# A change to a kernel

A Trainium2 kernel in raw Bass. Each change is traced through the code before it is run; then its result is given, and at the end why.

## The inputs

The reference program's inputs, by name, type and shape:

~~~text
x: float32 [3125, 64]
src: int32 [100000]
dst: int32 [100000]
edge_attr_64: float32 [100000, 64]
L0_gnn_Wq: float32 [64, 256]
L0_gnn_Wk: float32 [64, 256]
L0_gnn_Wv: float32 [64, 256]
L0_gnn_Wo: float32 [256, 64]
L0_gnn_gamma: float32 [64]
L0_gnn_beta: float32 [64]
L1_gnn_W0: float32 [3, 64, 64]
L1_gnn_b0: float32 [64]
L1_gnn_W1: float32 [3, 64, 64]
L1_gnn_b1: float32 [64]
L2_gnn_W1: float32 [64, 128]
L2_gnn_b1: float32 [128]
L2_gnn_ln_g: float32 [128]
L2_gnn_ln_b: float32 [128]
L2_gnn_W2: float32 [128, 64]
L2_gnn_b2: float32 [64]
L2_gnn_eps: float32 [1]
L3_gnn_fc_w: float32 [64, 64]
L3_gnn_attn_w: float32 [1, 128]
~~~

## The kernel

This version passes the check below. Parts that the changes do not touch are left out, as marked.

~~~python
from contextlib import ExitStack
import numpy as np
import concourse.bass as bass
import concourse.mybir as mybir
F32 = mybir.dt.float32
BF16 = mybir.dt.bfloat16
I32 = mybir.dt.int32
I16 = mybir.dt.int16
ALU = mybir.AluOpType
ACT = mybir.ActivationFunctionType
AX = mybir.AxisListType
P = 128
# ... lines 13 to 16 left out
NB = -(-N // P)
NP = NB * P
LAST = N - (NB - 1) * P
TP = 125
T = 8
GE = TP * T
G = E // GE
W = 40
NPW = NP + W
SP3 = 3
KW = SP3 * W
KEYS = NB * W
MAXWIN = -(-N // W)
IC = 62
assert P * IC > G * MAXWIN and G * GE == E and KEYS <= 1024
# ... lines 32 to 37 left out
class Own:
    def __init__(self, eng, sem, base=0):
        self.eng, self.sem, self.base, self.n = eng, sem, base, 0
    def did(self, ins):
        ins.then_inc(self.sem, 1)
        self.n += 1
        return self.n
    def settle(self, step=None):
        self.eng.wait_ge(self.sem, self.base + (step or self.n))
    def step(self, ins):
        self.did(ins)
        self.settle()
def over(ap, shape):
    return ap.unsqueeze(2).to_broadcast(shape)
def norm_steps(nc, own, src, out, tmp, st, width, relu, act_turn):
# ... lines 53 to 55 left out
    own.step(nc.vector.tensor_scalar(st[:, 1, 0:b], st[:, 0, 0:b], 1.0 / width, None, ALU.mult))
    own.step(nc.vector.tensor_tensor(out, src, over(st[:, 1, 0:b], full), ALU.subtract))
    own.step(nc.vector.tensor_tensor(tmp, out, out, ALU.mult))
    own.step(nc.vector.tensor_reduce(st[:, 0, 0:b], tmp, AX.X, ALU.add))
    own.step(nc.vector.tensor_scalar(st[:, 1, 0:b], st[:, 0, 0:b], 1.0 / width, EPS, ALU.mult, ALU.add))
    own.step(nc.vector.reciprocal(st[:, 2, 0:b], st[:, 1, 0:b]))
    act_turn()
    own.step(nc.vector.tensor_tensor(tmp, out, over(st[:, 3, 0:b], full), ALU.mult))
# ... lines 64 to 67 left out
def prepare(nc, I, S, sb, sem):
# ... lines 69 to 79 left out
    dg = carve(GE, I32)
    ramp = carve(KEYS, I32)
# ... lines 82 to 100 left out
    edges = carve(G * 3 * T).rearrange("p (g k t) -> p g k t", g=G, k=3)
    assert at[0] <= NB * NP
    q = {n: sem("p_" + n) for n in (
        "x", "src", "dst", "dgrp", "w", "const", "own", "ownp", "var", "root", "wdone", "wtp", "wt", "mk", "mkc",
        "tile", "nw", "cum", "items", "h", "htp", "ht", "r", "hi", "rem", "mid", "lo", "stored", "pads", "edges")}
    with nc.Block() as block:
        @block.sync
        def _(sp):
# ... lines 109 to 111 left out
            sp.dma_start(dg[0:G, :], I["dst"].rearrange("(g e) -> g e", g=G)).then_inc(q["dgrp"], 16)
            sp.dma_start(srcI[0:TP, :].rearrange("p (g t) -> p g t", t=T),
                         I["src"].rearrange("(g p t) -> p g t", p=TP, t=T)).then_inc(q["src"], 16)
            sp.dma_start(dstI[0:TP, :].rearrange("p (g t) -> p g t", t=T),
                         I["dst"].rearrange("(g p t) -> p g t", p=TP, t=T)).then_inc(q["dst"], 16)
# ... lines 117 to 119 left out
            sp.wait_ge(q["items"], 1)
            sp.dma_start(S.items.rearrange("(p c) k -> p (c k)", p=P), item.rearrange("p c k -> p (c k)")).then_inc(q["stored"], 16)
# ... lines 122 to 124 left out
            sp.wait_ge(q["lo"], NB)
            sp.dma_start(S.r3[0:NP].rearrange("(b p) s c -> p b (s c)", p=P), R3.rearrange("p b s c -> p b (s c)")).then_inc(q["stored"], 16)
            sp.wait_ge(q["edges"], 1)
            sp.dma_start(S.edges.rearrange("g p k t -> p g (k t)"), edges[0:TP].rearrange("p g k t -> p g (k t)")).then_inc(q["stored"], 16)
            sp.wait_ge(q["stored"], 80)
        @block.gpsimd
        def _(g):
            own = Own(g, q["ownp"])
            own.did(g.memset(S.ident[:, :], 0.0))
            own.did(g.memset(tri, 1.0))
            own.did(g.memset(shift, 0.0))
            g.iota(ramp, pattern=[[1, KEYS]], base=0, channel_multiplier=0).then_inc(q["const"], 1)
            g.iota(ibase, pattern=[[1, IC]], base=0, channel_multiplier=IC).then_inc(q["const"], 1)
            g.iota(w40, pattern=[[W, MAXWIN]], base=W, channel_multiplier=0).then_inc(q["const"], 1)
            g.iota(S.third[:, :], pattern=[[0, 1]], base=0, channel_multiplier=171).then_inc(q["const"], 1)
            own.settle()
            g.affine_select(out=S.ident[:, :], in_=S.ident[:, :], compare_op=ALU.not_equal, fill=1.0, base=0,
                            pattern=[[-1, P]], channel_multiplier=1).then_inc(q["const"], 1)
            g.affine_select(out=tri, in_=tri, compare_op=ALU.is_ge, fill=0.0, base=0,
                            pattern=[[1, P]], channel_multiplier=-1).then_inc(q["const"], 1)
            own.step(g.affine_select(out=shift, in_=shift, compare_op=ALU.not_equal, fill=1.0, base=-1,
                                     pattern=[[-1, P]], channel_multiplier=1))
            own.step(g.affine_select(out=shift, in_=shift, compare_op=ALU.not_equal, fill=-1.0, base=0,
# ... lines 148 to 152 left out
        def _(v):
            own = Own(v, q["own"])
# ... lines 155 to 157 left out
            own.did(v.memset(zero, 0.0))
            own.did(v.memset(S.hpT[:, :], 0.0))
            v.wait_ge(q["const"], 7)
            own.did(v.tensor_copy(S.ramp[:, :], ramp))
            own.did(v.tensor_copy(S.identb[:, :], S.ident[:, :]))
            own.step(v.tensor_scalar(S.third[:, :], S.third[:, :], 9, None, ALU.logical_shift_right))
            own.did(v.tensor_copy(S.thirdf[:, :], S.third[:, :]))
            v.wait_ge(q["dgrp"], 16)
            own.did(v.tensor_reduce(gm[0:G, 0:1], dg[0:G, :], AX.X, ALU.max))
            own.step(v.tensor_reduce(gm[0:G, 1:2], dg[0:G, :], AX.X, ALU.min))
            own.step(v.tensor_tensor(gm[0:G, 2:3], gm[0:G, 0:1], gm[0:G, 1:2], ALU.subtract))
# ... lines 169 to 171 left out
            v.tensor_copy(nwB[0:G, :], gm[0:G, 4:5].to_broadcast([G, P])).then_inc(q["nw"], 1)
            v.wait_ge(q["cum"], 1)
            own.step(v.tensor_tensor(gm[0:G, 5:6], S.bank[1][0:G, 0:1], gm[0:G, 4:5], ALU.subtract))
            own.step(v.scalar_tensor_tensor(gm[0:G, 6:7], gm[0:G, 5:6], -float(W), gm[0:G, 1:2], ALU.mult, ALU.add))
            v.tensor_copy(dB[0:G, :], gm[0:G, 6:7].to_broadcast([G, P])).then_inc(q["nw"], 1)
            own.did(v.tensor_copy(ends[:, 0:G], S.bank[0][:, 0:G]))
            v.wait_ge(q["cum"], 2)
            own.step(v.tensor_copy(jumps[:, 0:G + 1], S.bank[2][:, 0:G + 1]))
            own.did(v.tensor_copy(S.count[:, 0:1], ends[0:1, G - 1:G]))
            own.step(v.scalar_tensor_tensor(jumps[:, G - 1:G], ends[:, G - 1:G], -float(W), jumps[:, G - 1:G], ALU.mult, ALU.add))
            own.step(v.tensor_scalar(jumps[:, G - 1:G], jumps[:, G - 1:G], float(NP - W), None, ALU.add))
# ... lines 183 to 186 left out
            own.step(v.tensor_tensor(past, over(ifl, full), ends[:, 0:G].unsqueeze(1).to_broadcast(full), ALU.is_ge))
            own.step(v.tensor_reduce(gi, past, AX.X, ALU.add))
            own.step(v.tensor_tensor(moved, past, jumps[:, 0:G].unsqueeze(1).to_broadcast(full), ALU.mult))
            own.step(v.tensor_reduce(bi, moved, AX.X, ALU.add))
            own.did(v.tensor_scalar(item[:, :, 0], gi, float(G - 1), None, ALU.min))
            own.step(v.tensor_scalar(bi, bi, jumps[:, G:G + 1], None, ALU.add))
            v.scalar_tensor_tensor(item[:, :, 1], ifl, float(W), bi, ALU.mult, ALU.add).then_inc(q["items"], 1)
# ... lines 194 to 200 left out
            v.wait_ge(q["dst"], 16)
            own.step(v.tensor_scalar(shI, srcI, 7, None, ALU.arith_shift_right))
            own.did(v.tensor_copy(edges[:, :, 1, :], shI.rearrange("p (g t) -> p g t", t=T)))
            own.step(v.tensor_scalar(srcI, srcI, P - 1, None, ALU.bitwise_and))
            own.did(v.tensor_scalar(edges[:, :, 2, :], srcI.rearrange("p (g t) -> p g t", t=T), -1.0, None, ALU.mult))
            own.step(v.tensor_copy(edges[:, :, 0, :], dstI.rearrange("p (g t) -> p g t", t=T)))
            v.sem_inc(q["edges"], 1)
            for b in range(NB):
                r = S.bank[4 + b % 4][:, 0:H * D]
                v.wait_ge(q["hi"], b + 1)
                v.tensor_tensor(rest[:, b % 4, 0:H * D], r, R3[:, b, 0, :], ALU.subtract).then_inc(q["rem"], 1)
                v.wait_ge(q["mid"], b + 1)
                v.tensor_tensor(R3[:, b, 2, :], rest[:, b % 4, 0:H * D], R3[:, b, 1, :], ALU.subtract).then_inc(q["lo"], 1)
        @block.scalar
        def _(act):
            act.wait_ge(q["var"], 1)
            root(nc, st, NB).then_inc(q["root"], 1)
            for k in range(3):
                act.wait_ge(q["wtp"], k + 1)
                nc.scalar.activation(WT[0:D, k, :], S.bank[(3, 5, 6)[k]][0:D, 0:H * D],
                                     ACT.Copy, scale=D ** -0.5 if k == 0 else 1.0).then_inc(q["wt"], 1)
# ... lines 222 to 231 left out
                    act.copy(R3[:, c, 0, :], S.bank[4 + c % 4][:, 0:H * D]).then_inc(q["hi"], 1)
                    act.wait_ge(q["rem"], c + 1)
                    act.copy(R3[:, c, 1, :], rest[:, c % 4, 0:H * D]).then_inc(q["mid"], 1)
        @block.tensor
        def _(pe):
            pe.wait_ge(q["const"], 7)
            pe.wait_ge(q["nw"], 1)
            pe.matmul(S.bank[0][:, 0:G], nwB[0:G, :], tri[0:G, 0:G], start=True, stop=True)
            pe.matmul(S.bank[1][0:G, 0:1], tri[0:G, 0:G], nwB[0:G, 0:1], start=True, stop=True).then_inc(q["cum"], 1)
            pe.wait_ge(q["nw"], 2)
            pe.matmul(S.bank[2][:, 0:G + 1], dB[0:G, :], shift[0:G, 0:G + 1], start=True, stop=True).then_inc(q["cum"], 1)
            pe.wait_ge(q["w"], 64)
            for k in range(3):
                o = S.bank[(3, 5, 6)[k]][0:D, 0:H * D]
                for h in range(H):
                    mm = pe.transpose(o[:, h * D:(h + 1) * D], Wt[0:D, k, h * D:(h + 1) * D], S.ident[0:D, 0:D])
                mm.then_inc(q["wtp"], 1)
            pe.wait_ge(q["wt"], 3)
            for h in range(H):
                c = slice(h * D, (h + 1) * D)
                pe.matmul(S.bank[7][0:D, c], WT[0:D, 1, c], WT[0:D, 0, c], start=True, stop=True)
                mm = pe.matmul(S.bank[4][0:D, c], WT[0:D, 2, c], Wo[0:D, h, :], start=True, stop=True)
            mm.then_inc(q["mk"], 1)
            pe.wait_ge(q["mkc"], 2)
            pe.wait_ge(q["h"], 1)
            for b in range(NB + 1):
                if b < NB:
                    if b >= 2:
                        pe.wait_ge(q["ht"], b - 1)
                    pe.transpose(S.bank[1 + b % 2][0:D, 0:P], Hn[:, b, :], S.ident[:, :]).then_inc(q["htp"], 1)
                if b >= 1:
                    c = b - 1
                    pe.wait_ge(q["ht"], c + 1)
                    if c >= 4:
                        pe.wait_ge(q["rem"], c - 3)
                    pe.matmul(S.bank[4 + c % 4][:, 0:H * D], HT[0:D, c * P:(c + 1) * P], Mk[0:D, :],
                              start=True, stop=True).then_inc(q["r"], 1)
def attend(nc, I, S, sb, sem):
    HT = T // 2
    spot = sb("spot", [P, 2, 2], I32)
    idx = sb("idx", [P, 2, T], I32)
# ... lines 273 to 280 stand in the diff
    AO = sb("AO", [P, 2, HT, H, W], F32)
    edges = sb("edges", [P, 2, 3, T], F32)
    small = sb("small", [P, 6, T * H], F32)
    last = sb("last", [1, 1], I32)
    thr = sb("thr", [P, 1], F32)
    ones = sb("ones", [P, 1], F32)
    U = sb("U", [D, H * W], F32)
    dl, key, top = (small[0:TP, k, 0:T] for k in range(3))
    score, expo, attn = (small[0:TP, k, :] for k in range(3, 6))
    q = {n: sem("a_" + n) for n in (
        "spot0", "spot1", "edges0", "edges1", "idx0", "idx1", "rwin0", "rwin1", "dstrow", "zero", "pad", "spot_free", "window_free",
        "there", "lo", "squares", "lo_free", "hot", "hot_free", "scores", "scores_free", "soft", "expo", "attn", "ao", "ao_free", "carrier",
        "idx_free", "counted", "count_free", "u", "u_free", "zeros", "proj", "proj_free", "own")}
    got = [[sem(f"a_got{s}{t}") for t in range(T)] for s in range(2)]
    STEPS = 9
    half = NB * NP // 2
    def pairs_of(eng):
        return eng.value_load(S.count[0:1, 1:2], min_val=1, max_val=-(-G * MAXWIN // 2))
    with nc.Block() as block:
        @block.sync
        def _(sp):
            sp.wait_ge(q["pad"], 1)
            n = pairs_of(sp)
            with sp.Fori(0, n) as j:
                for s in range(2):
                    i = j * 2 + s
                    g = sp.value_load(S.items[bass.ds(i, 1), 0:1], min_val=0, max_val=G - 1)
                    b = sp.value_load(S.items[bass.ds(i, 1), 1:2], min_val=0, max_val=NP - W)
                    sp.wait_ge(q["spot_free"], i + 1)
                    sp.dma_start(spot[:, s, :], S.items[bass.ds(i, 1), :].to_broadcast([P, 2])).then_inc(q[f"spot{s}"], 16)
                    sp.wait_ge(q["lo"], i + 1)
                    sp.dma_start(edges[0:TP, s, :, :], S.edges[bass.ds(g, 1)].rearrange("g p k t -> p (g k) t")).then_inc(q[f"edges{s}"], 16)
                    sp.wait_ge(q["idx_free"], i + 1)
                    sp.dma_start(idx[0:TP, s, :], I["src"][bass.ds(g * GE, GE)].rearrange("(p t) -> p t", t=T)).then_inc(q[f"idx{s}"], 16)
                    sp.wait_ge(q["window_free"], i + 1)
                    sp.dma_start(rwin[:, s, :], S.r3[bass.ds(b, W)].rearrange("n s c -> (n s) c")).then_inc(q[f"rwin{s}"], 16)
# ... lines 317 to 322 stand in the diff
        def _(g):
            g.memset(idx[:, :, :], 0.0).then_inc(q["pad"], 1)
            g.memset(hsrc[:, 1, :, :], 0.0).then_inc(q["zeros"], 1)
            g.memset(AO[:, :, :, :, :], 0.0).then_inc(q["zeros"], 1)
            g.memset(ones[:, :], 1.0).then_inc(q["zeros"], 1)
            g.memset(S.A[:, half:2 * half].bitcast(F32), 0.0).then_inc(q["zero"], 1)
            g.sem_inc(q["ao"], 2)
            def gather(n, s, seen):
                g.wait_ge(q[f"idx{s}"], seen)
                for t in range(T):
                    if t % HT == 0:
                        g.wait_ge(q["ao_free"], 2 * n + t // HT + 1)
                        g.sem_inc(q["carrier"], 1)
                    g.indirect_dma_start(out=hsrc[:, s, t, :], out_offset=None, in_=S.h0[:, :],
                                         in_offset=bass.IndirectOffsetOnAxis(ap=idx[:, s, t:t + 1], axis=0)
                                         ).then_inc(got[s][t], 16)
            gather(0, 0, 16)
            shape = [TP, HT, H, W]
            n = pairs_of(g)
            with g.Fori(0, n) as j:
                for s in range(2):
                    i = j * 2 + s
                    gather(i + 1, 1 - s, j * 16 + 16 + 16 * s)
                    g.wait_ge(q["attn"], i + 1)
                    for hf in range(2):
                        t0 = hf * HT
                        g.tensor_tensor(AO[0:TP, hf, :, :, :], at[0:TP, t0:t0 + HT, :].unsqueeze(2).to_broadcast(shape),
                                        attn.rearrange("p (t h) -> p t h", h=H)[:, t0:t0 + HT, :].unsqueeze(3).to_broadcast(shape),
                                        ALU.mult).then_inc(q["ao"], 1)
            for t in range(T):
                g.wait_ge(got[0][t], n * 16 + 16)
        @block.vector
        def _(v):
            v.sem_inc(q["spot_free"], 2)
            v.sem_inc(q["there"], 1)
            v.sem_inc(q["scores_free"], 2)
            v.sem_inc(q["proj_free"], 1)
            v.sem_inc(q["count_free"], 2)
            v.sem_inc(q["idx_free"], 2)
            first = Own(v, q["own"])
# ... lines 363 to 372 stand in the diff
                    def keys(t0, t1):
                        for t in range(t0, t1):
                            v.wait_ge(q["hot_free"], T * i + t + 1)
                            v.tensor_scalar(hot[0:TP, t % 4, :], S.ramp[0:TP, :], key[:, t:t + 1], None,
                                            ALU.is_equal).then_inc(q["hot"], 1)
                    def products(hf):
                        v.wait_ge(q["scores"], 2 * i + hf + 1)
                        for t in range(HT):
                            v.wait_ge(got[s][HT * hf + t], j * 16 + 16)
                        v.tensor_tensor(prod[0:TP, :].rearrange("p (t h f) -> p t h f", t=HT, h=H),
                                        S.ps[0:TP, hf * 1024:(hf + 1) * 1024].rearrange("p (t h f) -> p t h f", t=HT, h=H),
                                        hsrc[0:TP, s, HT * hf:HT * (hf + 1), :].unsqueeze(2).to_broadcast(four),
                                        ALU.mult).then_inc(q["scores_free"], 1)
                    def sums(hf):
                        v.wait_ge(q["scores_free"], 2 * i + hf + 3)
                        return own.did(v.tensor_reduce(score[:, hf * HT * H:(hf + 1) * HT * H],
                                                       prod[0:TP, :].rearrange("p (c f) -> p c f", f=D), AX.X, ALU.add))
                    def add_counts(k):
# ... lines 391 to 412 stand in the diff
                    sums(0)
                    keys(4, 6)
                    own.settle()
                    products(1)
                    v.sem_inc(q["idx_free"], 1)
                    keys(6, 8)
                    summed = sums(1)
                    v.wait_ge(q["ao"], 2 * i + 2)
# ... lines 421 to 427 stand in the diff
                    own.settle(topped)
                    v.tensor_tensor(s4, s4, over(top, [TP, T, H]), ALU.subtract).then_inc(q["soft"], 1)
                    add_counts(1)
                    v.wait_ge(q["proj"], i + 2)
                    v.tensor_tensor(S.hpT[:, bass.ds(before, W)], S.hpT[:, bass.ds(before, W)], S.ps[0:D, 3584:3584 + W],
                                    ALU.add).then_inc(q["proj_free"], 1)
                    v.wait_ge(q["expo"], i + 1)
                    own.step(v.tensor_reduce(top, e4, AX.X, ALU.add))
                    own.step(v.reciprocal(top, top))
                    v.tensor_tensor(a4, e4, over(top, [TP, T, H]), ALU.mult).then_inc(q["attn"], 1)
                    assert own.n == STEPS + s, (own.n, s)
            n = pairs_of(v)
            b = v.value_load(last[0:1, 0:1], min_val=0, max_val=NP - W)
            v.wait_ge(q["proj"], n * 2 + 2)
            v.tensor_tensor(S.hpT[:, bass.ds(b, W)], S.hpT[:, bass.ds(b, W)], S.ps[0:D, 3584:3584 + W], ALU.add)
        @block.scalar
        def _(act):
            act.sem_inc(q["u_free"], 1)
            act.sem_inc(q["lo"], 2)
            act.wait_ge(q["zeros"], 3)
            def bring_sums(n):
# ... lines 449 to 472 stand in the diff
            pe.wait_ge(q["zeros"], 3)
            def weigh(n, hf, s):
                if hf == 0:
                    pe.wait_ge(q["u_free"], n + 1)
                pe.wait_ge(q["ao"], 2 * n + hf + 1)
                for t in range(hf * HT, hf * HT + HT):
                    mm = pe.matmul(S.ps[0:D, 3072:3072 + H * W], hsrc[0:TP, s, t, :],
                                   AO[0:TP, hf, t % HT, :, :].rearrange("p h w -> p (h w)"),
                                   start=(t == 0), stop=(t == T - 1))
                mm.then_inc(q["ao_free"], 1)
                if hf == 1:
                    pe.wait_ge(q["ao_free"], 2 * n + 4)
                    pe.sem_inc(q["u"], 1)
            def project(n):
                pe.wait_ge(q["u_free"], n + 2)
                pe.wait_ge(q["proj_free"], n + 1)
                pe.sem_inc(q["carrier"], 1)
                for h in range(H):
                    mm = pe.matmul(S.ps[0:D, 3584:3584 + W], S.Mo[:, h * D:(h + 1) * D], U[:, h * W:(h + 1) * W],
                                   start=(h == 0), stop=(h == H - 1))
                mm.then_inc(q["proj"], 1)
            n = pairs_of(pe)
            with pe.Fori(0, n) as j:
                for s in range(2):
                    i = j * 2 + s
                    pe.wait_ge(q["there"], i + 2)
                    pe.wait_ge(q[f"rwin{s}"], j * 16 + 16)
                    for t in range(T):
# ... lines 501 to 507 stand in the diff
                    pe.wait_ge(q["lo"], i + 3)
# ... lines 509 to 517 stand in the diff
                            pe.sem_inc(q["window_free"], 1)
                        if t in (1, 3):
                            weigh(i, t // 2, 1 - s)
                    pe.wait_ge(q["hot_free"], T * i + T + 4)
                    pe.sem_inc(q["lo_free"], 1)
                    pe.sem_inc(q["counted"], 1)
                    project(i)
            for hf in range(2):
                weigh(n * 2, hf, 1)
            project(n * 2)
def turn(nc, I, S, sb, sem):
    f3 = [P, NB, D]
    X, Hn, Y, tmp = (sb(n, f3, F32)[:, :, :] for n in ("t_x", "t_h", "t_y", "t_tmp"))
    st = sb("t_st", [P, 4, NB], F32)[:, :, :]
    deg = sb("t_deg", [P, 4, NB], F32)
    gam = sb("t_gam", [P, 2, D], F32)
    ones = sb("t_ones", [P, 1], BF16)
    q = {n: sem("t_" + n) for n in (
        "x", "h", "gam", "own", "pair", "pair_free_v", "pair_free_a", "hpt", "hpt_free", "one", "var", "root", "turned",
        "deg", "rdeg", "rootd", "store", "stored", "var2", "root2", "hdone", "pads", "all", "row", "rowc")}
    steps = (NB - 1) // 2
    assert NB % 2 == 1 and steps % 6 == 0
    def block_at(r, c):
        return S.A[:, bass.ds(r * NP + c * P, P)]
    with nc.Block() as block:
        @block.sync
        def _(sp):
            sp.dma_start(Hn, S.h0.rearrange("(b p) f -> p b f", p=P)).then_inc(q["h"], 16)
            sp.wait_ge(q["pads"], 1)
            sp.dma_start(X[:, 0:NB - 1, :], I["x"][0:(NB - 1) * P, :].rearrange("(b p) f -> p b f", p=P)).then_inc(q["x"], 16)
            sp.dma_start(X[0:LAST, NB - 1, :], I["x"][(NB - 1) * P:N, :]).then_inc(q["x"], 16)
            sp.dma_start(gam[:, 0, :], I["L0_gnn_gamma"].unsqueeze(0).to_broadcast([P, D])).then_inc(q["gam"], 16)
            sp.dma_start(gam[:, 1, :], I["L0_gnn_beta"].unsqueeze(0).to_broadcast([P, D])).then_inc(q["gam"], 16)
            sp.wait_ge(q["store"], 1)
            sp.dma_start(S.xs.rearrange("(b p) f -> p b f", p=P), X).then_inc(q["stored"], 16)
            sp.wait_ge(q["hdone"], 1)
            sp.dma_start(S.hs.rearrange("(b p) f -> p b f", p=P), Hn).then_inc(q["stored"], 16)
            sp.wait_ge(q["stored"], 32)
        @block.tensor
        def _(pe):
            for b in range(NB):
                if b % 8 == 0 and b >= 16:
                    pe.wait_ge(q["hpt_free"], b // 8 - 1)
                mm = pe.transpose(S.ps[:, 3072 + 512 * (b // 8 % 2) + D * (b % 8):3072 + 512 * (b // 8 % 2) + D * (b % 8) + D],
# ... lines 562 to 582 left out
            for n in range(7):
# ... lines 584 to 586 left out
                for j in range(NB):
                    mm = pe.matmul(S.bank[n % 6][0:1, 0:w], ones[:, :], S.A[:, j * NP + 512 * n:j * NP + 512 * n + w],
# ... lines 589 to 621 left out
        def _(v):
            own = Own(v, q["own"])
            v.sem_inc(q["pair_free_v"], 3)
            v.memset(X[:, NB - 1, :], 0.0).then_inc(q["pads"], 1)
            own.did(v.memset(ones[:, :], 1.0))
# ... lines 627 to 648 left out
            row = lambda k: gam[:, k, :].unsqueeze(1).to_broadcast(f3)
            own.step(v.tensor_tensor(tmp, tmp, row(0), ALU.mult))
# ... lines 651 to 657 left out
            own.did(v.tensor_tensor(tb[:, 0:NB - 1, :], S.A[:, 0:(NB - 1) * (NP + P)].rearrange("p (b n) -> p b n", n=NP + P)[:, :, 0:P],
                                    S.identb[:, :].unsqueeze(1).to_broadcast(wide), ALU.mult))
            own.step(v.tensor_tensor(tb[:, NB - 1, :], S.A[:, (NB - 1) * (NP + P):NB * NP], S.identb[:, :], ALU.mult))
            own.step(v.tensor_reduce(deg[:, 3, :], tb, AX.X, ALU.add))
            v.wait_ge(q["turned"], 1)
            own.step(v.tensor_tensor(deg[:, 0, :], S.bank[7][:, 0:NB], deg[:, 3, :], ALU.subtract))
# ... lines 664 to 668 left out
            own.step(v.tensor_tensor(S.dinv[:, 0, :], deg[:, 2, :], deg[:, 0, :], ALU.mult))
            own.did(v.tensor_scalar(S.dinv[:, 1, :], S.dinv[:, 0, :], 2.0, None, ALU.mult))
            own.step(v.tensor_tensor(S.dinv[:, 2, :], S.dinv[:, 0, :], deg[:, 3, :], ALU.mult))
def split3(nc, own, src, parts):
    v = nc.vector
    own.step(v.tensor_copy(parts[:, :, 0, :], src))
    own.step(v.tensor_tensor(src, src, parts[:, :, 0, :], ALU.subtract))
    own.step(v.tensor_copy(parts[:, :, 1, :], src))
    own.step(v.tensor_tensor(parts[:, :, 2, :], src, parts[:, :, 1, :], ALU.subtract))
# ... lines 678 to 704 left out
def chebyshev(nc, I, S, sb, sem):
# ... lines 706 to 712 left out
    bias = sb("c_b", [P, 2, D], F32)
# ... lines 714 to 719 left out
    with nc.Block() as block:
        @block.sync
        def _(sp):
            sp.dma_start(T0, S.hs.rearrange("(b p) f -> p b f", p=P)).then_inc(q["h"], 16)
            sp.dma_start(X, S.xs.rearrange("(b p) f -> p b f", p=P)).then_inc(q["x"], 16)
            for k, (w, b) in enumerate(((I["L1_gnn_W0"], I["L1_gnn_b0"]), (I["L1_gnn_W1"], I["L1_gnn_b1"]))):
                sp.dma_start(Wc[:, k, :, :], w.rearrange("k i o -> i k o")).then_inc(q["w"], 16)
                sp.dma_start(bias[:, k, :], b.unsqueeze(0).to_broadcast([P, D])).then_inc(q["w"], 16)
            sp.wait_ge(q["zeros"], 1)
            for a in range(NACC):
                sp.dma_start(S.acc[a].rearrange("(p b) f -> p b f", p=P),
                             zeros[:, 0:D].unsqueeze(1).to_broadcast([P, ACCR // P, D])).then_inc(q["stored"], 16)
# ... lines 732 to 739 left out
        def _(pe):
            for c in range(2):
                for k in range(2):
                    p = props[2 * c + k]
                    pe.wait_ge(q["ready"], 2 * c + k + 1)
                    with pe.Fori(0, NB // UN) as i:
                        for m in range(UN):
                            pe.wait_ge(p["free"], i * UN + m + 1)
                            for j in range(NB):
                                mm = pe.matmul(S.bank[m][:, 0:SP3 * D], S.A[:, bass.ds(i * (UN * P) + (j * NP + m * P), P)],
# ... lines 750 to 761 left out
        def _(v):
            own = Own(v, q["own"])
            v.memset(zeros[:, :], 0.0).then_inc(q["zeros"], 1)
            v.wait_ge(q["h"], 16)
            for c in range(2):
                for k, (src, out) in enumerate(((T0, T1), (T1, T2))):
                    p = props[2 * c + k]
                    v.sem_inc(p["free"], UN)
                    own.step(v.tensor_tensor(tmp, src, over(S.dinv[:, 0, :], f3), ALU.mult))
# ... lines 771 to 774 left out
                    with v.Fori(0, NB // UN) as i:
                        mine = Own(v, p["own"], i * (UN * 3))
                        for m in range(UN):
                            b = i * UN + m
                            cols = bass.ds(i * (UN * D) + m * D, D)
# ... lines 780 to 783 left out
                            mine.step(v.scalar_tensor_tensor(red[:, m % 2, :], sf[:, cols], S.dinv[:, 2, bass.ds(b, 1)],
                                                             red[:, m % 2, :], ALU.mult, ALU.subtract))
                            if k == 0:
                                mine.step(v.tensor_scalar(of[:, cols], red[:, m % 2, :], S.dinv[:, 0, bass.ds(b, 1)], None, ALU.mult))
                            else:
                                mine.step(v.scalar_tensor_tensor(of[:, cols], red[:, m % 2, :], S.dinv[:, 1, bass.ds(b, 1)],
                                                                 T0.rearrange("p b f -> p (b f)")[:, cols], ALU.mult, ALU.subtract))
# ... lines 791 to 793 left out
                for b in range(NB):
                    v.wait_ge(lins[c]["lin"], b + 1)
                    own.step(v.tensor_tensor(T0[:, b, :], S.bank[4 + b % 2][:, 0:D], bias[:, c, :], ALU.add))
# ... lines 797 to 808 left out
def messages(nc, I, S, sb, sem):
    spot = sb("m_spot", [P, 2, 2], I32)
    scol = sb("m_scol", [P, 2, T], I32)
    dcol = sb("m_dcol", [P, 2, T], I32)
    dstrow = sb("m_dstrow", [KW, GE], I32)
    srcrow = sb("m_srcrow", [TP, GE], I32)
    hwin = sb("m_hwin", [KW, 2, D], BF16)
    feat = sb("m_feat", [TP, 2, T, D], F32)
    there = sb("m_there", [KW, 2, GE], BF16)
    same = sb("m_same", [TP, 2, T, TP], F32)
    before = sb("m_before", [P, TP], F32)
# ... lines 820 to 824 left out
    small = sb("m_small", [P, 6, T], F32)
    spare = sb("m_spare", [P, 1], F32)
    sparei = sb("m_sparei", [P, T], I32)
    thr = sb("m_thr", [P, 1], F32)
    dl, inside, cnt, gap, ge0 = (small[0:TP, k, :] for k in range(5))
    valid = sb("m_valid", [TP, 2, T], F32)
    q = {n: sem("m_" + n) for n in (
        "spot0", "spot1", "scol0", "scol1", "dcol0", "dcol1", "hwin0", "hwin1", "feat0", "feat1", "dstrow", "srcrow",
        "cols_free", "dstrow_free", "srcrow_free", "window_free", "feat_free", "there", "near", "near_free", "x", "x_free",
# ... lines 834 to 836 left out
    STEPS = 13
    def pairs_of(eng):
        return eng.value_load(S.count[0:1, 1:2], min_val=1, max_val=-(-G * MAXWIN // 2))
    with nc.Block() as block:
        @block.sync
        def _(sp):
            with sp.Fori(0, pairs_of(sp)) as j:
                for s in range(2):
                    i = j * 2 + s
                    g = sp.value_load(S.items[bass.ds(i, 1), 0:1], min_val=0, max_val=G - 1)
                    b = sp.value_load(S.items[bass.ds(i, 1), 1:2], min_val=0, max_val=NP - W)
                    sp.wait_ge(q["cols_free"], i + 1)
                    sp.dma_start(spot[:, s, :], S.items[bass.ds(i, 1), :].to_broadcast([P, 2])).then_inc(q[f"spot{s}"], 16)
                    sp.dma_start(dcol[0:TP, s, :], I["dst"][bass.ds(g * GE, GE)].rearrange("(p t) -> p t", t=T)).then_inc(q[f"dcol{s}"], 16)
                    sp.dma_start(scol[0:TP, s, :], I["src"][bass.ds(g * GE, GE)].rearrange("(p t) -> p t", t=T)).then_inc(q[f"scol{s}"], 16)
                    sp.wait_ge(q["window_free"], i + 1)
                    sp.dma_start(hwin[:, s, :], S.h3[bass.ds(b, W)].rearrange("n s f -> (n s) f")).then_inc(q[f"hwin{s}"], 16)
                    sp.wait_ge(q["feat_free"], i + 1)
                    sp.dma_start(feat[:, s, :, :], I["edge_attr_64"][bass.ds(g * GE, GE), :].rearrange("(p t) f -> p t f", t=T)).then_inc(q[f"feat{s}"], 16)
                    sp.wait_ge(q["dstrow_free"], i + 1)
                    sp.dma_start(dstrow[:, :], I["dst"][bass.ds(g * GE, GE)].unsqueeze(0).to_broadcast([KW, GE])).then_inc(q["dstrow"], 16)
                    sp.wait_ge(q["srcrow_free"], i + 1)
                    sp.dma_start(srcrow[:, :], I["src"][bass.ds(g * GE, GE)].unsqueeze(0).to_broadcast([TP, GE])).then_inc(q["srcrow"], 16)
        @block.gpsimd
        def _(g):
            g.iota(sparei[:, :], pattern=[[0, T]], base=NP, channel_multiplier=1).then_inc(q["const"], 1)
# ... lines 863 to 865 left out
            g.affine_select(out=before[:, :], in_=before[:, :], compare_op=ALU.is_gt, fill=0.0, base=0,
                            pattern=[[-1, TP]], channel_multiplier=1).then_inc(q["const2"], 1)
            for a in range(NACC):
                g.indirect_dma_start(out=S.acc[a], out_offset=bass.IndirectOffsetOnAxis(ap=sparei[:, 0:1], axis=0),
# ... lines 870 to 874 left out
            with g.Fori(0, n) as j:
                for s in range(2):
# ... lines 877 to 879 left out
                    for t in range(T):
# ... lines 881 to 884 left out
                        g.indirect_dma_start(out=S.acc[t % NACC], out_offset=bass.IndirectOffsetOnAxis(ap=to[:, s, t:t + 1], axis=0),
# ... lines 886 to 890 left out
        def _(v):
# ... lines 892 to 894 left out
            first = Own(v, q["own"])
            first.did(v.tensor_copy(spare[:, :], sparei[:, 0:1]))
            first.did(v.tensor_copy(to[:, :, :], sparei[:, :].unsqueeze(1).to_broadcast([P, 2, T])))
            v.wait_ge(q["const2"], 1)
            with v.Fori(0, pairs_of(v)) as j:
                for s in range(2):
                    i = j * 2 + s
                    own = Own(v, q["own"], i * STEPS + 2)
                    v.wait_ge(q[f"spot{s}"], j * 16 + 16)
                    own.did(v.tensor_scalar(thr[0:KW, :], S.thirdf[0:KW, :], spot[0:KW, s, 1:2], None, ALU.add))
                    v.wait_ge(q[f"dcol{s}"], j * 16 + 16)
                    own.step(v.tensor_scalar(dl, dcol[0:TP, s, :], spot[0:TP, s, 1:2], None, ALU.subtract))
                    own.step(v.tensor_scalar(ge0, dl, 0.0, None, ALU.is_ge))
                    v.wait_ge(q["msg_free"], i + 1)
                    own.did(v.scalar_tensor_tensor(valid[:, s, :], dl, float(W), ge0, ALU.is_lt, ALU.mult))
                    v.wait_ge(q["window_free"], i + 1)
                    v.wait_ge(q["dstrow"], i * 16 + 16)
                    own.step(v.tensor_scalar(there[:, s, :], dstrow[:, :], thr[0:KW, :], None, ALU.is_equal))
                    v.sem_inc(q["dstrow_free"], 1)
                    v.sem_inc(q["there"], 1)
# ... lines 915 to 918 left out
                    own.step(v.tensor_tensor(same[:, s, :, :], srcrow[:, :].rearrange("k (p t) -> k t p", t=T),
                                             over(scol[0:TP, s, :], full), ALU.is_equal))
                    v.sem_inc(q["srcrow_free"], 1)
                    v.sem_inc(q["same"], 1)
                    own.step(v.tensor_tensor(junk[:, :, :], same[:, s, :, :], before[0:TP, :].unsqueeze(1).to_broadcast(full), ALU.mult))
# ... lines 924 to 927 left out
                    own.did(v.tensor_tensor(xin[:, :, :], S.bank[s][0:TP, :].rearrange("p (t f) -> p t f", t=T),
# ... lines 929 to 933 left out
                    own.step(v.tensor_scalar(gap, scol[0:TP, s, :], -1.0, spare[0:TP, :], ALU.mult, ALU.add))
                    own.step(v.tensor_tensor(gap, gap, cnt, ALU.mult))
# ... lines 936 to 939 left out
                    assert own.n == STEPS, own.n
        @block.scalar
        def _(act):
            act.sem_inc(q["x_free"], 1)
            act.sem_inc(q["msg_free"], 2)
            with act.Fori(0, pairs_of(act)) as j:
                for s in range(2):
# ... lines 947 to 949 left out
                    for t in range(T):
                        op = nc.scalar.activation(msg[:, s, t, :], xin[:, t, :], ACT.Relu, scale=valid[:, s, t:t + 1])
# ... lines 952 to 959 left out
        def _(pe):
            pe.sem_inc(q["window_free"], 2)
            pe.sem_inc(q["same_free"], 2)
            pe.sem_inc(q["sum_free"], 2)
            with pe.Fori(0, pairs_of(pe)) as j:
                for s in range(2):
                    i = j * 2 + s
                    pe.wait_ge(q["there"], i + 1)
                    pe.wait_ge(q[f"hwin{s}"], j * 16 + 16)
                    pe.wait_ge(q["near_free"], i + 1)
                    for t in range(T):
                        mm = pe.matmul(S.bank[s][0:TP, t * D:(t + 1) * D],
                                       there[:, s, :].rearrange("k (p t) -> k t p", t=T)[:, t, :], hwin[:, s, :],
# ... lines 973 to 975 left out
                    pe.sem_inc(q["window_free"], 1)
# ... lines 977 to 985 left out
def mlp(nc, I, S, sb, sem):
# ... lines 987 to 993 left out
    rows = sb("l_rows", [P, 3, 2 * D], F32)
# ... lines 995 to 1004 left out
    with nc.Block() as block:
        @block.sync
        def _(sp):
            by = "(b p) f -> p b f"
            sp.dma_start(Hm, S.h2.rearrange(by, p=P)).then_inc(q["h"], 16)
            sp.dma_start(eps[:, :], I["L2_gnn_eps"].unsqueeze(0).to_broadcast([P, 1])).then_inc(q["h"], 16)
# ... lines 1011 to 1015 left out
            for k, r in enumerate((I["L2_gnn_b1"], I["L2_gnn_ln_g"], I["L2_gnn_ln_b"])):
                sp.dma_start(rows[:, k, :], r.unsqueeze(0).to_broadcast([P, 2 * D])).then_inc(q["w"], 16)
            sp.dma_start(b2[:, :], I["L2_gnn_b2"].unsqueeze(0).to_broadcast([P, D])).then_inc(q["w"], 16)
# ... lines 1019 to 1057 left out
        def _(v):
            own = Own(v, q["own"])
            v.wait_ge(q["h"], 32)
            v.wait_ge(q["acc"], 16 * NACC)
            own.did(v.tensor_tensor(accs[0], accs[0], accs[1], ALU.add))
            own.step(v.tensor_tensor(accs[2], accs[2], accs[3], ALU.add))
            own.step(v.tensor_tensor(accs[0], accs[0], accs[2], ALU.add))
            own.step(v.scalar_tensor_tensor(accs[0], Hm, eps[:, :], accs[0], ALU.mult, ALU.add))
# ... lines 1066 to 1068 left out
            for b in range(NB):
                v.wait_ge(lins[0]["lin"], b + 1)
                v.tensor_tensor(Y[:, b, :], S.bank[4 + b % 2][:, 0:2 * D], rows[:, 0, :], ALU.add).then_inc(lins[0]["lin_used"], 1)
# ... lines 1072 to 1078 left out
            row = lambda k: rows[:, k, :].unsqueeze(1).to_broadcast([P, NB, 2 * D])
            own.step(v.tensor_tensor(tmp, tmp, row(1), ALU.mult))
# ... lines 1081 to 1084 left out
            own.step(v.tensor_tensor(X, X, b2[:, :].unsqueeze(1).to_broadcast(f3), ALU.add))
# ... lines 1086 to 1097 left out
def gat(nc, I, S, sb, sem, out):
# ... lines 1099 to 1117 left out
    with nc.Block() as block:
        @block.sync
        def _(sp):
            sp.dma_start(qrow[:, :], S.es.unsqueeze(0).to_broadcast([P, NP])).then_inc(q["es"], 16)
            sp.dma_start(Z[:, :, :], S.z.rearrange("(b p) f -> p b f", p=P)).then_inc(q["z"], 16)
            with sp.Fori(0, NB - 1) as j:
                sp.wait_ge(q["x_free"], j + 1)
                sp.dma_start(xb[:, :], S.x3[bass.ds(j * P, P), :]).then_inc(q["x"], 16)
                sp.wait_ge(q["ob"], j + 1)
                sp.dma_start(out[bass.ds(j * P, P), :], ob[:, :]).then_inc(q["out"], 16)
# ... lines 1128 to 1135 left out
        def _(v):
            own = Own(v, q["own"])
# ... lines 1138 to 1143 left out
            own.step(v.tensor_scalar(c[:, 1:2], c[:, 0:1], -1.0, 1.0, ALU.mult, ALU.add))
            own.step(v.tensor_scalar(qrow[:, :], qrow[:, :], c[:, 1:2], None, ALU.add))
            v.wait_ge(q["z"], 16)
            own.step(v.tensor_scalar(edc[:, :], Z[:, :, D + 1], c[:, 1:2], None, ALU.subtract))
# ... lines 1148 to 1150 left out
            def greatest(mine, j, k):
                a, n = CUT[k] * P, size(k)
                mine.did(v.scalar_tensor_tensor(mask[:, 0:n], S.A[:, bass.ds(j * NP + a, n)], 1.0, qrow[:, a:a + n],
                                                ALU.min, ALU.mult))
                return lambda: mine.step(v.tensor_reduce(c[:, 4 + k:5 + k], mask[:, 0:n], AX.X, ALU.max))
            def bound(mine, j):
                v.wait_ge(q["top_free"], j + 1)
                mine.did(v.tensor_copy(c[:, 11:12], edc[:, bass.ds(j, 1)]))
                mine.step(v.tensor_reduce(c[:, 8:9], c[:, 4:4 + NC], AX.X, ALU.max))
                mine.step(v.tensor_tensor(c[:, 12:13], c[:, 8:9], c[:, 11:12], ALU.add))
                mine.step(v.scalar_tensor_tensor(c[:, 12:13], c[:, 12:13], 0.01, c[:, 12:13], ALU.mult, ALU.max))
                mine.did(v.tensor_tensor(c[:, 9:10], c[:, 11:12], c[:, 12:13], ALU.subtract))
                mine.step(v.scalar_tensor_tensor(c[:, 10:11], c[:, 11:12], 0.01, c[:, 12:13], ALU.mult, ALU.subtract))
# ... lines 1164 to 1172 left out
            def finish(mine, j):
                v.wait_ge(q["num"], j + 1)
                num = S.bank[6]
                mine.step(v.tensor_scalar(c[:, 12:13], num[:, D:D + 1], 0.0, None, ALU.is_equal))
# ... lines 1177 to 1180 left out
                mine.step(v.scalar_tensor_tensor(ob[:, :], num[:, 0:D], c[:, 14:15], xb[:, :], ALU.mult, ALU.add))
# ... lines 1182 to 1184 left out
            mine = Own(v, q["own2"])
            for k in range(NC):
                reduced = greatest(mine, 0, k)
                mine.settle()
                reduced()
            bound(mine, 0)
            def weights(mine, j, last_block):
                for k in range(NC):
                    reduced = greatest(mine, j + 1, k)
                    greater(j, k)
                    mine.settle()
# ... lines 1196 to 1200 left out
            with v.Fori(0, NB - 2) as j:
                mine = Own(v, q["own2"], j * (BOUND + END) + 2 * BOUND)
                weights(mine, j + 1, True)
                assert mine.n == BOUND + END
            mine = Own(v, q["own2"], NB * BOUND + (NB - 2) * END)
# ... lines 1206 to 1210 left out
        def _(act):
            act.sem_inc(q["top_free"], 1)
            act.wait_ge(q["ready"], 1)
            def exponentials(j, k):
# ... lines 1215 to 1219 left out
                nc.scalar.activation(low[:, k % 2, 0:n], prob[:, k, 0:n], ACT.Exp, bias=c[:, 10:11], scale=0.01).then_inc(q["mid"], 1)
                act.wait_ge(q["mid"], j * NC + k + 1)
                nc.scalar.activation(prob[:, k, 0:n], prob[:, k, 0:n], ACT.Exp, bias=c[:, 9:10]).then_inc(q["prob"], 1)
# ... lines 1223 to 1245 left out
        def _(g):
            with g.Fori(0, NB) as j:
                for k in range(NC):
                    a, n = CUT[k] * P, size(k)
                    g.wait_ge(q["high"], j * NC + k + 3)
                    g.tensor_tensor(prob[:, k, 0:n], prob[:, k, 0:n], S.A[:, bass.ds(j * NP + a, n)], ALU.mult).then_inc(q["weigh"], 1)
# ... lines 1252 to 1284 left out
def build(nc, I, out):
    with ExitStack() as ctx:
        def sb_in(stack):
            return lambda name, shape, dt: stack.enter_context(nc.sbuf_tensor(name, shape, dt))
# ... lines 1289 to 1295 left out
        S = Shared()
        S.A = keep("A", [P, NB * NP], BF16)
        S.ident = keep("ident", [P, P], F32)
        S.identb = keep("identb", [P, P], BF16)
        S.count = keep("count", [1, 3], I32)
        S.third = keep("third", [P, 1], I32)
        S.thirdf = keep("thirdf", [P, 1], F32)
        S.dinv = keep("dinv", [P, 3, NB], F32)
        S.ps = ctx.enter_context(nc.psum_tensor("ps", [P, 4096], F32))
        S.bank = [S.ps[:, 512 * k:512 * (k + 1)] for k in range(8)]
        S.items = dram("items", [P * IC, 2], I32)
        S.h0, S.xs, S.hs, S.x2, S.h2 = (dram(n, [NP, D]) for n in ("h0", "x1", "h1", "x2", "h2"))
        S.edges = dram("edge_table", [G, TP, 3, T])
        S.r3 = dram("r3", [NPW, SP3, H * D], BF16)
        S.h3 = dram("h3", [NPW, SP3, D], BF16)
        S.acc = [dram(f"acc{a}", [ACCR, D]) for a in range(NACC)]
        S.x3 = dram("x3", [NP, D])
        S.z = dram("z", [NP, D + 2])
        S.es = dram("es", [NP])
        with ExitStack() as layer0:
# ... lines 1316 to 1318 left out
            S.ramp = more("ramp", [P, KEYS], I16)
# ... lines 1320 to 1332 left out
_INS = ['x', 'src', 'dst', 'edge_attr_64', 'L0_gnn_Wq', 'L0_gnn_Wk', 'L0_gnn_Wv', 'L0_gnn_Wo', 'L0_gnn_gamma',
# ... lines 1334 to 1350 left out
~~~

## The check

Each version is built for the chip and then run in the instruction-level simulator with its race detector on. The run must end, and the outputs must be finite and agree with the reference within bounds. A version can fail by a data race, a semaphore race, a deadlock, NaN or inf, wrong values, a read of memory that it has not written, or a refusal by the build. The simulator fills memory that was never written with NaN and refuses most reads of bytes that still belong to an earlier tile.

## Change 1, to the kernel above

~~~diff
--- before.py
+++ after.py
@@ -273,8 +273,8 @@
     dstrow = sb("dstrow", [KW, GE], I32)
     rwin = sb("rwin", [KW, 2, H * D], BF16)
     hsrc = sb("hsrc", [P, 2, T, D], F32)
-    there = sb("there", [KW, 2, GE], BF16)
-    lo = sb("lo", [P, T, P], BF16)
+    there = sb("there", [KW, GE], BF16)
+    lo = sb("lo", [P, 2, T, P], BF16)
     hot = sb("hot", [P, 4, KEYS], BF16)
     prod = sb("prod", [P, HT * H * D], F32)
     at = sb("at", [P, T, W], BF16)
@@ -317,6 +317,12 @@
                     sp.wait_ge(q["there"], i + 1)
                     sp.dma_start(dstrow[:, :], I["dst"][bass.ds(g * GE, GE)].unsqueeze(0).to_broadcast([KW, GE])).then_inc(q["dstrow"], 16)
             g = sp.value_load(S.items[bass.ds(n * 2, 1), 0:1], min_val=0, max_val=G - 1)
+            sp.wait_ge(q["spot_free"], n * 2 + 1)
+            sp.dma_start(spot[:, 0, :], S.items[bass.ds(n * 2, 1), :].to_broadcast([P, 2])).then_inc(q["spot0"], 16)
+            sp.wait_ge(q["lo"], n * 2 + 1)
+            sp.dma_start(edges[0:TP, 0, :, :], S.edges[bass.ds(g, 1)].rearrange("g p k t -> p (g k) t")).then_inc(q["edges0"], 16)
+            sp.wait_ge(q["there"], n * 2 + 1)
+            sp.dma_start(dstrow[:, :], I["dst"][bass.ds(g * GE, GE)].unsqueeze(0).to_broadcast([KW, GE])).then_inc(q["dstrow"], 16)
             sp.wait_ge(q["idx_free"], n * 2 + 1)
             sp.dma_start(idx[0:TP, 0, :], I["src"][bass.ds(g * GE, GE)].rearrange("(p t) -> p t", t=T)).then_inc(q["idx0"], 16)
         @block.gpsimd
@@ -363,10 +369,22 @@
             first.step(v.memset(last[:, :], 0.0))
             v.memset(S.A[:, 0:half].bitcast(F32), 0.0).then_inc(q["zero"], 1)
             v.wait_ge(q["zero"], 2)
+            def place(own, n, s, seen):
+                v.wait_ge(q[f"spot{s}"], seen)
+                own.did(v.tensor_scalar(thr[0:KW, :], S.thirdf[0:KW, :], spot[0:KW, s, 1:2], None, ALU.add))
+                v.wait_ge(q[f"edges{s}"], seen)
+                own.settle()
+                own.did(v.tensor_scalar(dl, edges[0:TP, s, 0, :], spot[0:TP, s, 1:2], None, ALU.subtract))
+                v.wait_ge(q["window_free"], n + 2)
+                v.wait_ge(q["dstrow"], n * 16 + 16)
+                own.settle()
+                v.tensor_scalar(there[:, :], dstrow[:, :], thr[0:KW, :], None, ALU.is_equal).then_inc(q["there"], 1)
+                own.did(v.scalar_tensor_tensor(key, dl, float(NB), edges[0:TP, s, 1, :], ALU.mult, ALU.add))
+            place(first, 0, 0, 16)
             with v.Fori(0, pairs_of(v)) as j:
                 for s in range(2):
                     i = j * 2 + s
-                    own = Own(v, q["own"], j * (2 * STEPS + 1) + s * STEPS + 1)
+                    own = Own(v, q["own"], j * (2 * STEPS + 1) + s * STEPS + 4)
                     th = "p (t h) -> p t h"
                     four = [TP, HT, H, D]
                     s4, e4, a4 = (x.rearrange(th, h=H) for x in (score, expo, attn))
@@ -391,22 +409,13 @@
                         part = S.A[:, :].rearrange("p (b n) -> p b n", b=NB)[:, :, bass.ds(b + k * (W // 2), W // 2)]
                         seen = S.ps[:, 2048 + 512 * k:2048 + 512 * k + KEYS // 2].rearrange("p (w b) -> p b w", b=NB)
                         v.tensor_tensor(part, part, seen, ALU.add).then_inc(q["count_free"], 1)
-                    v.wait_ge(q[f"spot{s}"], j * 16 + 16)
-                    own.did(v.tensor_scalar(thr[0:KW, :], S.thirdf[0:KW, :], spot[0:KW, s, 1:2], None, ALU.add))
-                    v.wait_ge(q[f"edges{s}"], j * 16 + 16)
-                    placed = own.did(v.tensor_scalar(dl, edges[0:TP, s, 0, :], spot[0:TP, s, 1:2], None, ALU.subtract))
                     b = v.value_load(spot[0:1, s, 1:2], min_val=0, max_val=NP - W)
                     if s == 0:
                         before, b0 = v.value_load(last[0:1, 0:1], min_val=0, max_val=NP - W), b
                     else:
                         before = b0
                         own.did(v.tensor_copy(last[:, :], spot[0:1, s, 1:2]))
-                    v.wait_ge(q["window_free"], i + 1)
-                    v.wait_ge(q["dstrow"], i * 16 + 16)
-                    own.settle(placed)
-                    v.tensor_scalar(there[:, s, :], dstrow[:, :], thr[0:KW, :], None, ALU.is_equal).then_inc(q["there"], 1)
-                    keyed = own.did(v.scalar_tensor_tensor(key, dl, float(NB), edges[0:TP, s, 1, :], ALU.mult, ALU.add))
-                    own.settle(keyed)
+                    v.wait_ge(q["own"], own.base)
                     keys(0, 2)
                     products(0)
                     keys(2, 4)
@@ -421,7 +430,8 @@
                     own.did(v.tensor_tensor(at[0:TP, :, :], S.ramp[0:TP, 0:W].unsqueeze(1).to_broadcast([TP, T, W]),
                                             over(dl, [TP, T, W]), ALU.is_equal))
                     v.sem_inc(q["spot_free"], 1)
-                    own.settle(summed)
+                    v.wait_ge(q["hot"], T * i + T)
+                    place(own, i + 1, 1 - s, j * 16 + 16 + 16 * s)
                     topped = own.did(v.tensor_reduce(top, s4, AX.X, ALU.max))
                     v.wait_ge(q["counted"], i + 1)
                     add_counts(0)
@@ -449,24 +459,27 @@
                 act.wait_ge(q["u"], n + 1)
                 act.wait_ge(q["proj"], n + 1)
                 act.copy(U[:, :], S.ps[0:D, 3072:3072 + H * W]).then_inc(q["u_free"], 1)
+            def rows(n, s, seen):
+                act.wait_ge(q[f"edges{s}"], seen)
+                act.wait_ge(q["lo_free"], n + 1)
+                for t in range(T):
+                    op = nc.scalar.activation(lo[0:TP, s, t, :], S.ramp[0:TP, 0:P], ACT.Square, bias=edges[0:TP, s, 2, t:t + 1])
+                op.then_inc(q["squares"], 1)
+                act.wait_ge(q["squares"], n + 1)
+                nc.scalar.activation(lo[0:TP, s, :, :], lo[0:TP, s, :, :], ACT.Relu, bias=ones[0:TP, :], scale=-1.0).then_inc(q["lo"], 1)
+            rows(0, 0, 16)
             with act.Fori(0, pairs_of(act)) as j:
                 for s in range(2):
                     i = j * 2 + s
-                    act.wait_ge(q[f"edges{s}"], j * 16 + 16)
-                    act.wait_ge(q["lo_free"], i + 1)
-                    for t in range(T):
-                        op = nc.scalar.activation(lo[0:TP, t, :], S.ramp[0:TP, 0:P], ACT.Square, bias=edges[0:TP, s, 2, t:t + 1])
-                    op.then_inc(q["squares"], 1)
-                    act.wait_ge(q["squares"], i + 1)
-                    nc.scalar.activation(lo[0:TP, :, :], lo[0:TP, :, :], ACT.Relu, bias=ones[0:TP, :], scale=-1.0).then_inc(q["lo"], 1)
                     bring_sums(i)
+                    rows(i + 1, 1 - s, j * 16 + 16 + 16 * s)
                     act.wait_ge(q["soft"], i + 1)
                     nc.scalar.activation(expo, score, ACT.Exp).then_inc(q["expo"], 1)
             bring_sums(pairs_of(act) * 2)
         @block.tensor
         def _(pe):
             pe.sem_inc(q["window_free"], 2)
-            pe.sem_inc(q["lo_free"], 1)
+            pe.sem_inc(q["lo_free"], 2)
             pe.sem_inc(q["hot_free"], 4)
             pe.sem_inc(q["ao_free"], 2)
             pe.sem_inc(q["proj"], 1)
@@ -501,7 +514,7 @@
                         if t % HT == 0:
                             pe.wait_ge(q["scores_free"], 2 * i + t // HT + 1)
                         mm = pe.matmul(S.ps[0:TP, t * 256:(t + 1) * 256],
-                                       there[:, s, :].rearrange("k (p t) -> k t p", t=T)[:, t, :], rwin[:, s, :],
+                                       there[:, :].rearrange("k (p t) -> k t p", t=T)[:, t, :], rwin[:, s, :],
                                        start=True, stop=True, skip_group_check=True)
                         if t % HT == HT - 1:
                             mm.then_inc(q["scores"], 1)
@@ -509,9 +522,9 @@
                     pe.wait_ge(q["count_free"], 2 * i + 2)
                     for t in range(T):
                         pe.wait_ge(q["hot"], T * i + t + 1)
-                        pe.matmul(S.ps[:, 2048:2048 + 500], lo[0:TP, t, :], hot[0:TP, t % 4, 0:500],
+                        pe.matmul(S.ps[:, 2048:2048 + 500], lo[0:TP, s, t, :], hot[0:TP, t % 4, 0:500],
                                   start=(t == 0), stop=(t == T - 1))
-                        pe.matmul(S.ps[:, 2560:2560 + 500], lo[0:TP, t, :], hot[0:TP, t % 4, 500:1000],
+                        pe.matmul(S.ps[:, 2560:2560 + 500], lo[0:TP, s, t, :], hot[0:TP, t % 4, 500:1000],
                                   start=(t == 0), stop=(t == T - 1)).then_inc(q["hot_free"], 1)
                         if t == 1:
                             pe.wait_ge(q["scores"], 2 * i + 2)
~~~

### Trace

1. The diff, hunk by hunk.
 - Buffers: `there` goes from `[KW, 2, GE]` to `[KW, GE]`; `lo` goes from `[P, T, P]` to `[P, 2, T, P]`.
 - SP: after its loop, item 2n is loaded into `spot[:,0]`, `edges[:,0]` and `dstrow`, under `spot_free`, `lo`, `there`.
 - Vector: new `place` (thr, dl, there, key), called once before the loop; the base becomes `+ 4`.
 - Vector loop: the head loses that work and waits for `own.base`; `place(own, i + 1, ...)` follows `at`, after a wait on `hot`; `own.settle(summed)` goes.
 - ACT: new `rows`, run for item 0 before the loop, then for i+1 after `bring_sums(i)`; `lo_free` starts at 2.
 - PE: `there[:, :]` and `lo[0:TP, s, t, :]` as stationary operands.

2. Space. GE = 125·8 = 1000, so `there` shrinks by 2000 bytes per partition and `lo` grows by 8·128·2 = 2048: +48 bytes. The other tensors include ones whose allocation is left out, so no exact total can be formed. NB = 25 fits `KEYS <= 1024` and the 500-column halves, making `S.A` 25·3200·2 = 160000 bytes. With H·D = 256, D = 64 and H = 4, as the PSUM slices suggest, the attend buffers sum to: spot 16, idx 64, dstrow 4000, rwin 1024, hsrc 4096, there 2000, lo 4096, hot 8000, prod 4096, at 640, AO 5120, edges 192, small 768, three scalars 12, U 640: 34764. Other visible persistent tensors (ident 512, identb 256, count 12, third and thirdf 8, dinv 300, ramp 2000) add 3088. `S.hpT` (about 12800 if fp32) and `S.Mo` (about 1024) bring the estimate near 211676, against about 208 KiB. It is tight, but 48 bytes, or 64 with 32-byte rounding, fits this estimate.

3. Is the count on `own` right? `first.step(v.memset(last...))` gives 1. `place(first, 0, 0, 16)` adds thr, dl and key: 4, the new base. In one iteration: two sums, `at`, three in place, topped, reduce, reciprocal = 9; for s=1 the copy of `last` makes 10. `assert own.n == STEPS + s` holds; a pair is 19 = 2·STEPS+1. For j=1, s=0 the base is 23 = 4+19. The counts agree.

4. Are place's operands ordered on Vector? The Trainium skill's VectorE page says that the DRAIN does not make a same-engine read-after-write safe, so each needs a wait.
 - thr: `own.settle()` stands between thr and `there`.
 - dl to key: the second `own.settle()` stands between.
 - key to `keys(0, 2)`: `v.wait_ge(q["own"], own.base)` covers every step of the preceding iteration, key included.
 - dl to `at` of the next iteration: settled in place.
 These close.

5. Are the old values still being read when place overwrites them?
 - key: `v.wait_ge(q["hot"], T * i + T)` needs all eight hot writes of item i; at i=0 that is 8. Their key reads are over.
 - dl: `at` reads it; the settle after thr waits for all steps so far, `at` included.
 - thr: the earlier `there` instruction read it. products(1) waited for `scores` 2i+2, from PE matmuls that waited for `there` i+2, so that instruction had finished.
 - The removed `own.settle(summed)`: the first settle inside place covers step `summed`, so `topped` still reads finished scores.

6. Does the single `there` get overwritten under PE? place(n) waits for `window_free` n+2. PE starts it at 2 and adds one per item at t==1, after `pe.wait_ge(q["scores"], 2 * i + 2)`. For n=0, 2 passes. For n=1, 3 needs item 0's `scores` 2, the completion of its t=7 matmul; by the skill's TensorE page matmuls complete in program order, so the earlier reads are done. For n=2n_pairs, the last item's release supplies the value. PE's own wait `there` i+2 is 2 at item 0: initial 1 plus place(0). Closed.

7. `spot`. SP waits for `spot_free` i+1, starting at 2: item 2 needs 3, which comes from iteration 0. By then thr and dl of place(0) were settled and the register load made. For s=1 the copy to `last` is covered by the middle `own.settle()` before the increment. `at` does not read spot. The `seen` values: s=0 wants spot1 at 16j+16, s=1 wants spot0 at 16j+32; the last wants 16n+16, supplied by the new tail DMA.

8. `edges`, with two readers. SP waits for `lo` i+1: item 2 needs 3, which is rows(0) complete, its squares waited for first. Does Vector's key read also end? SP waited for `spot_free` i+1 just before; that increment is in iteration i-2, after its `own.base` wait, which covers key of place(i-2). Both readers have also passed their edge-semaphore waits, so no two DMAs in flight share one.

9. `lo` slots. rows(n) waits for `lo_free` n+1. Start 2: items 0 and 1 pass; item 2 needs 3, added after PE's wait `hot_free` 8·0+12, when all item-0 matmuls are complete. PE waits for `lo` i+3: 3 at item 0 from the initial 2 plus rows(0). `squares` n+1 counts one per rows call, before the in-place Relu. ACT reads `ones` after the `zeros` wait.

10. `dstrow`. SP waits for `there` i+1; item 1 needs 2, place(0)'s compare done. The tail waits for `there` 2n+1, which place(2n-1) gives in iteration 2n-2. Vector waits for 16·2n+16 in its last iteration, and the tail DMA meets it.

11. Is there a cycle? In Vector iteration i, place(i+1) needs SP's loads for i+1: `spot_free` i+2 (iteration i-1), `lo` i+2 (rows(i-1)), `idx_free` i+2 (iteration i-1), `window_free` i+2 (PE item i-1), `there` i+2 (place(i)). All are earlier. Its `window_free` i+3 needs PE at t==1 of item i, hence `lo` i+3 from rows(i), run in ACT iteration i-1 before its `soft` wait. That rows call follows bring_sums(i-1), needing `u` from PE's t=3 weigh in item i-1, also earlier. PE's first weigh needs attn of item i-1, which Vector finished before entering i. ACT's rows(i+1) needs edges(i+1) and `lo_free` i+2, from item i-1. No link runs forward.

12. Last trip and indices. Item 2n was already read for its group; its window now feeds only thr and dl, with no register bound, and its `there`, `key` and `lo` go unused. The Vector register load of spot stays inside the loop. Every tail DMA is waited for: spot0 and edges0 by Vector, dstrow by Vector, idx0 by GpSimd.

13. Operands: the PE stationary slices start at partition 0, the new two-slot Relu writes one slot of `[TP, T, P]` from itself as before, and the compare writes bf16 to SBUF. The riskiest new access is the write of the single `there` for item i+1 while PE may still read it; `v.wait_ge(q["window_free"], n + 2)` closes it. What remains is the tight space, which moves by only 48 bytes. The forecast is that the version passes.

Verdict before the run: it passes the check (chance of passing: 90 in 100).

### Result

The version passed the check.

## Why change 1 passed

A near version failed with a data race:

~~~text
RaceCondition: Single-core race (core 0)
WRITE(small) without proper synchronization with prior op READ(small) which is DVE instruction #117, but this WRITE is only synchronized with DVE instructions through #113.
Prior Instruction I-1076 : DVE TensorTensor wait:S[a_ao]>=R[DVE_tmp_1054] out=[dt.bfloat16@at_set:[[320, 125], [1, 320]]] in=[dt.int16@ramp_set:[[1000, 125], [0, 8], [1, 40]], dt.float32@small_set:[[192, 125], [1, 8], [0, 40]]] op=AluOpType.is_equal  update:S[a_own]++1
[cut]
~~~

From that version to this one:

~~~diff
--- before.py
+++ after.py
@@ -374,4 +374,5 @@
                 own.did(v.tensor_scalar(thr[0:KW, :], S.thirdf[0:KW, :], spot[0:KW, s, 1:2], None, ALU.add))
                 v.wait_ge(q[f"edges{s}"], seen)
+                own.settle()
                 own.did(v.tensor_scalar(dl, edges[0:TP, s, 0, :], spot[0:TP, s, 1:2], None, ALU.subtract))
                 v.wait_ge(q["window_free"], n + 2)
@@ -430,4 +431,5 @@
                                             over(dl, [TP, T, W]), ALU.is_equal))
                     v.sem_inc(q["spot_free"], 1)
+                    v.wait_ge(q["hot"], T * i + T)
                     place(own, i + 1, 1 - s, j * 16 + 16 + 16 * s)
                     topped = own.did(v.tensor_reduce(top, s4, AX.X, ALU.max))
~~~

The most fragile place is `place(own, i + 1, ...)`, which follows the `at` compare with only a semaphore increment and the wait on `hot` between. `at` reads `dl` for item i through `over(dl, [TP, T, W])`, and `place` then overwrites the same `dl` for item i+1. The line that keeps this right is the first `own.settle()` in `place`, after the `edges` wait. With no argument it waits for `own.n`, which by then includes `at` and the `thr` step.

The near version lacks that line, and its run shows the effect. It also lacks `v.wait_ge(q["hot"], T * i + T)`, which orders the overwrite of `key` after the `hot` compares that read it; that wait does not cover `at`, which is issued after those compares. The message gives the prior reader as a DVE TensorTensor `is_equal` with output `at_set` and inputs `ramp_set` and `small_set`, instruction #117. The WRITE(small) was ordered only through #113. The writer is not named. By the code it is the `dl` subtraction: `thr` lies outside `small`, and `key` is written after a later settle that covers `at`. The waits on `spot` and `edges` are met by DMAs and do not prove that `at` has ended.

The deciding rule comes from the message: issue order between two compute instructions on Vector does not count as ordering, so an overwrite needs a wait or an explicit drain after the earlier read. The VectorE page measures the read-after-write form on trn2. This write-after-read form on a chip is not run.

The trace in hindsight. The forecast was right. Step 5 decided it: "dl: `at` reads it; the settle after thr waits for all steps so far, `at` included." That is the pair the near version's message points to. Step 13 ranks the single `there` as the riskiest access, while the near run broke on `dl`, which step 5 had already closed. Step 2 rested on left-out allocations, with sizes for `S.hpT` and `S.Mo` estimated; the pass settles that the buffers fit. It also agrees, in the simulator, with the counts and waits of steps 3 and 9 to 11.

To carry over. When work for the next item is moved up behind the last reader of a shared scratch row, check that a wait covering that reader's own step stands before the new write, even on the same engine.
